# A change to a kernel

A Trainium2 kernel in Tile. Each change is traced through the code before it is run; then its result is given, and at the end why.

## The inputs

From the reference program:

~~~python
kernel_name = 'mk_gnn_preln_d1_gnn_r8_49c34e'
_drawn_inputs = setup_inputs
def setup_inputs(seed: int=0):
    np.random.seed(seed)
    _w = jnp.asarray
    def _rec_inputs():
        import jax
        import jax.numpy as jnp
        _gk = jax.random.key(seed)
        x = -0.000202 + 1 * jax.random.normal(jax.random.fold_in(_gk, 1), (12500, 128), jnp.float32)
        _s = jax.random.randint(jax.random.fold_in(_gk, 2), (200000,), 0, 12500, jnp.int32)
        _d = jax.random.randint(jax.random.fold_in(_gk, 3), (200000,), 0, 12500, jnp.int32)
        _loop = jnp.arange(12500, dtype=jnp.int32)
        src = jnp.concatenate([_s, _d, _loop])
        dst = jnp.concatenate([_d, _s, _loop])
        _o = jnp.argsort(dst, stable=True)
        src = src[_o]
        dst = dst[_o]
        edge_attr_64 = 0.000155561 + 1.00019 * jax.random.normal(jax.random.fold_in(_gk, 11), (412500, 64), jnp.float32)
        return (x, src, dst, edge_attr_64)
    x, src, dst, edge_attr_64 = _rec_inputs()
    def _L0_gnn_setup():
        import jax, jax.numpy as jnp
        import numpy as np
        N_NODES, N_EDGES = (6250, 75000)
        NODE_DIM, EDGE_DIM = (128, 64)
        H, HD = (4, 32)
        key = jax.random.key(seed)
        k = jax.random.split(key, 6)
        node_features = jax.random.normal(k[0], (N_NODES, NODE_DIM), jnp.float32)
        edge_indices = jax.random.randint(k[1], (2, N_EDGES), 0, N_NODES, jnp.int32)
        edge_features = jax.random.normal(k[2], (N_EDGES, EDGE_DIM), jnp.float32)
        W_node = jax.random.normal(k[3], (H * HD, NODE_DIM), jnp.float32) / np.sqrt(NODE_DIM).astype(np.float32)
        W_edge = jax.random.normal(k[4], (H * HD, EDGE_DIM), jnp.float32) / np.sqrt(EDGE_DIM).astype(np.float32)
        a = jax.random.normal(k[5], (H, 3 * HD), jnp.float32)
        return {'node_features': node_features, 'edge_indices': edge_indices, 'edge_features': edge_features, 'W_node': W_node, 'W_edge': W_edge, 'a': a}
    _L0_gnn_all = _L0_gnn_setup()
    _L0_gnn_in = {k: v for k, v in _L0_gnn_all.items() if k in ('W_node', 'W_edge', 'a')}
    del _L0_gnn_all
    return {'x': x, 'src': src, 'dst': dst, 'edge_attr_64': edge_attr_64, 'L0_gnn_W_node': _L0_gnn_in['W_node'], 'L0_gnn_W_edge': _L0_gnn_in['W_edge'], 'L0_gnn_a': _L0_gnn_in['a']}
def setup_inputs(seed=0):
    import zlib
    import numpy as np
    out = dict(_drawn_inputs(seed))
    spreads = {}
    factors = {}
    for name, (base, spread) in spreads.items():
        noise = np.random.default_rng([zlib.crc32(name.encode()), seed]).standard_normal(out[name].shape)
        drawn = base * np.exp(spread * noise) if base else spread * noise
        out[name] = jnp.asarray(drawn.astype(out[name].dtype))
    for name, factor in factors.items():
        out[name] = (out[name] * factor).astype(out[name].dtype)
    return out
~~~

## The kernel

This version passes the check below. Parts that the changes do not touch are left out, as marked.

~~~python
from contextlib import ExitStack
import concourse.bass as bass
import concourse.tile as tile
from concourse import mybir
from concourse.bass import ds
from concourse.masks import make_identity
from concourse._compat import with_exitstack
F32 = mybir.dt.float32
BF16 = mybir.dt.bfloat16
I32 = mybir.dt.int32
U8 = mybir.dt.uint8
AF = mybir.ActivationFunctionType
OP = mybir.AluOpType
AX = mybir.AxisListType
ENG = mybir.EngineType
P = 128
N = 12500
D = 128
E = 412500
K = 64
H = 4
HD = D // H
T = 7
CE = T * P
CT = 2 * T
NCH = -(-E // CE)
LAST = -(-(E - (NCH - 1) * CE) // P)
SB = 4
CB = 2 * SB - 1
NBT = -(-NCH // CB)
ALONE = 4
NSC = -(-(NCH + CB) // 2)
NC2 = NSC * 2
HALF = 4 * P
MB = 2
MC = MB * CB
W = 32
G = 4
RING = 3
AHEAD = 4
EARLY = 5
NB = -(-N // P)
NQ = NB * (P // W)
GB = 7
XB = 9
LOOSE = 2
RAW = (T * CB, 2 * XB)
XS = 3
R = 2 * SB * H
NQT = P // R
AW = HD + 3
HB = HD + 1
EROW = H * AW
ROW = EROW + H
SPLIT = 2 * AW
RUN = (G - 1) * ROW + SPLIT
BUF = max(CE, MC * 2 * AW, CB * H * AW)
BANKS = 2
BIG = 2.0**100
ROWSEMS = 8
WIDE = ROW * 4
NODE = H * 4
LEVELS = 5
RINGS = 8192
RL = 32
SPROWS = 112
FRONT = 64
ACTROWS = 80
EVERY = 2
EPS = 1e-5
def tiles_of(c):
    return 0 if c >= NCH else T if c < NCH - 1 else LAST
def rows_of(c, t):
    return min(P, E - c * CE - t * P)
def chunk_of(b):
    return min(b * CB, NCH)
def by_row(b):
    return (2 if b % EVERY == 0 and b < NBT - 1 else 1) if LOOSE < b < NBT else 0
def merges():
    pairs = [(b, b + MB - 1) for b in range(0, NBT - ALONE, MB)]
    return pairs + [(b, b) for b in range(len(pairs) * MB, NBT)]
def merge_of(b):
    return next((i, j) for i, j in merges() if i <= b <= j)
def chunks_of(first, last):
    return chunk_of(last + 1) - chunk_of(first)
def parts():
    got, b0 = [], 0
    for n in [GB] * (NB // GB - 1) + [GB // 2, GB - GB // 2]:
        last = (b0 + n) * P + 2 * W
        b = next((b for _, b in merges() if chunk_of(b + 1) * CE * N >= last * E), NBT - 1)
        got.append((b0, n, b if b0 + n < NB else NBT - 1))
        b0 += n
    return got
def groups_of(n):
    if n <= 4:
        return [(0, n, 0)]
    return [(0, 4, 0), (n - 4, 4, n - 4)]
# ... lines 98 to 110 left out
):
    nc = tc.nc
    NG = -(-NC2 // P)
    const = ctx.enter_context(tc.tile_pool(name="const", bufs=1))
    dram = ctx.enter_context(tc.tile_pool(name="dram", bufs=1, space=bass.MemoryType.DRAM))
    padded = dram.tile([NB * P + 1, ROW], F32, name="table")
    table = padded[:NB * P, :]
    table_b = padded.bitcast(U8).rearrange("n c -> (n c)")
    near = dram.tile([NB * P, H], F32, name="near")
    near_b = near.bitcast(U8).rearrange("n c -> (n c)")
    pens = dram.tile([NC2, CE + 1], F32, name="pens")
    ident = const.tile([P, P], F32, name="ident")
    make_identity(nc, ident)
    rsame = const.tile([P, W], F32, name="rsame")
    tsel = const.tile([P, P // W], F32, name="tsel")
    riota = const.tile([P, W], F32, name="riota")
    nc.gpsimd.iota(riota, pattern=[[1, W]], base=0, channel_multiplier=0,
                   allow_small_or_imprecise_dtypes=True)
    eps = const.tile([P, 1], F32, name="eps")
    nc.gpsimd.memset(eps, EPS)
    rcol = const.tile([P, 1], F32, name="rcol")
    pid_c = const.tile([P, 1], I32, name="pid_c")
    nc.gpsimd.iota(pid_c, pattern=[[0, 1]], base=0, channel_multiplier=1)
    floor = const.tile([P, NC2], F32, name="floor")
    acc = const.tile([P, NQ, AW], F32, name="acc")
    spared = [0]
    def spare(n):
        spared[0] += n
        return acc.rearrange("p q d -> p (q d)")[:, spared[0] - n:spared[0]]
    lastm = const.tile([P, NC2, 2], F32, name="lastm")
    new = const.tile([P, NC2], F32, name="new")
    shared = const.tile([P, NC2], I32, name="shared")
    q0 = shared[0:1, :]
    row_at = shared[P // 2:P // 2 + NBT - 2, :2 * P]
    least_b = const.tile([1, NC2], I32, name="least_b")
    wa3 = const.tile([P, SB, R], F32, name="wa3")
    ext = const.tile([P, NG, 2], F32, name="ext")
    base = const.tile([1, NC2], F32, name="base")
    bad = const.tile([1, NC2], F32, name="bad")
    left_row = bad[:, :NSC]
    logits = const.tile([P, T, R], F32, name="logits")
    nc.gpsimd.memset(logits, 0.0)
    pen_sb = const.tile([R, CE + 1], F32, name="pen_sb")
    nc.gpsimd.memset(pen_sb, 0.0)
    total = const.tile([1, 1], I32, name="total")
    lw = const.tile([P, CB, W * H], F32, name="lw")
    power = const.tile([P, LEVELS], I32, name="power")
    for k in range(LEVELS):
        nc.vector.memset(power[:, k:k + 1], W >> (k + 1))
    gate = const.tile([P, 1], F32, name="gate")
    carry_m = const.tile([P, 1], F32, name="carry_m")
    nc.gpsimd.memset(carry_m, 0.0)
    carry = const.tile([P, AW - 1], F32, name="carry")
    nc.gpsimd.memset(carry, 0.0)
    near_sems = [tc.alloc_semaphore(f"near{k}") for k in range(2)]
    near_done = [0, 0]
    late_sems, late_done = [tc.alloc_semaphore("late")], [0]
    row_sems = [tc.alloc_semaphore(f"rows{k}") for k in range(ROWSEMS)]
    row_done = [0] * ROWSEMS
    lone_sems = [tc.alloc_semaphore(f"lone{k}") for k in range(ROWSEMS)]
    lone_done = [0] * ROWSEMS
    indices = ctx.enter_context(tc.tile_pool(name="indices", bufs=AHEAD))
    opening = ctx.enter_context(tc.tile_pool(name="ring0", bufs=1))
    second = ctx.enter_context(tc.tile_pool(name="ring1", bufs=1))
    def index(b):
        t = indices.tile([P, CB, 2, T], I32, name="ends")
        nc.sync.dma_start(t.rearrange("p q w t -> p (q w t)"), ends[:, chunk_of(b) * 2 * T:(chunk_of(b) + CB) * 2 * T])
        return t
    with (
        tc.manual_schedule(),
        tc.tile_pool(name="prep3", bufs=2) as p3,
        tc.tile_pool(name="prep1", bufs=1) as p1,
        tc.tile_pool(name="prep2", bufs=2) as p2,
        tc.tile_pool(name="prep_ps1", bufs=1, space=bass.MemoryType.PSUM) as pp1,
        tc.tile_pool(name="prep_ps", bufs=2, space=bass.MemoryType.PSUM) as pps,
    ):
        early = [index(b) for b in range(2)]
        raw = [opening.tile([P, T * CB, ROW], F32, name="hs"), second.tile([P, T * CB, ROW], F32, name="hs")]
# ... lines 189 to 194 left out
        wn = p1.tile([P, D], F32, name="wn")
        nc.scalar.dma_start(wn, w_node)
        we = p1.tile([P, 2, K], F32, name="we")
        for s in range(2):
            nc.scalar.dma_start(we[:, s, :], w_edge)
        ac = p1.tile([P, 3], F32, name="ac")
        nc.scalar.dma_start(ac, a_col)
        first = p1.tile([P, 1], F32, name="first")
        nc.scalar.activation(first, eps, AF.Sqrt)
        pid = p1.tile([P, 1], I32, name="pid")
        nc.vector.tensor_copy(pid, pid_c)
        pr = p1.tile([P, 2], I32, name="pr")
        nc.vector.tensor_scalar(pr[:, 0:1], pid, W - 1, None, op0=OP.bitwise_and)
        nc.vector.tensor_scalar(pr[:, 1:2], pid, 5, None, op0=OP.arith_shift_right)
        prf = p1.tile([P, 2], F32, name="prf")
# ... lines 210 to 217 left out
        tn = p1.tile([P, NB, H], F32, name="tn")
        loaded = []
        def load_extents():
            for g in range(NG):
                n = min(P, NC2 - g * P)
                dch = p3.tile([P, XB, D], F32, name="xg", bufs=5).rearrange("p b d -> p (b d)")[:, :CE].bitcast(I32)
                nc.sync.dma_start(dch[:n, :], dstc[g * P:g * P + n, :])
                loaded.append(dch)
        def lines():
            t = p3.tile([P, XB, D], F32, name="xg", bufs=5).rearrange("p b d -> p (b d)")
            return t[:, :NC2], t[:, NC2:2 * NC2]
        def extent(g):
            n = min(P, NC2 - g * P)
            dch = loaded[g]
            pen = p3.tile([P, XB, ROW], F32, name="rows").rearrange("p b d -> p (b d)")[:, :CE + 1]
            rise = p3.tile([P, XB, D], F32, name="xg", bufs=5).rearrange("p b d -> p (b d)")[:, :CE - 1].bitcast(I32)
            nc.vector.memset(pen[:, ::CE], -BIG)
            nc.vector.tensor_tensor(rise[:n, :], dch[:n, 1:], dch[:n, :CE - 1], op=OP.subtract)
            nc.vector.tensor_scalar(pen[:n, 1:CE], rise[:n, :], 0.0, -BIG, op0=OP.not_equal, op1=OP.mult)
            nc.sync.dma_start(pens[g * P:g * P + n, :], pen[:n, :])
            nc.vector.tensor_reduce(ext[:n, g, 0:1], dch[:n, :], AX.X, OP.min)
            nc.vector.tensor_reduce(ext[:n, g, 1:2], rise[:n, :], AX.X, OP.min)
# ... lines 240 to 243 left out
        def load_rows(b0, n):
# ... lines 245 to 249 left out
            else:
                full = min(n, (N - b0 * P) // P)
                s.x = p3.tile([P, XB, D], F32, name="xg", bufs=5)
# ... lines 253 to 258 left out
            s.stats = p2.tile([P, XB, 2, 3], F32, name="stats", bufs=5)
# ... lines 260 to 265 left out
        def measure(u):
            s = u.s
            for i in range(u.i0, u.i0 + u.m):
                nc.vector.bn_stats(s.stats[:, i, :, :].rearrange("p a b -> p (a b)"), s.x[:, i, :])
            if u is not s.units[-1]:
                return
            n = s.n
            tot = p2.tile([P, XB, 2], F32, name="tot", bufs=5)
            nc.vector.tensor_tensor(tot[:, :n, :], s.stats[:, :n, 0, 1:], s.stats[:, :n, 1, 1:], op=OP.add)
            dif = p2.tile([P, XB], F32, name="dif", bufs=5)
# ... lines 276 to 280 left out
        def root(s):
            n = s.n
            s.rstd = p2.tile([P, XB], F32, name="rstd", bufs=5)
            nc.scalar.activation(s.rstd[:, :n], s.var, AF.Sqrt, bias=eps, scale=1.0 / D)
            rooted.append(s)
        def deviate(s):
            n = s.n
            nc.vector.reciprocal(s.rstd[:, :n], s.rstd[:, :n])
            s.shift = p2.tile([P, XB], F32, name="shift", bufs=5)
            nc.vector.scalar_tensor_tensor(s.shift[:, :n], s.mean2, -0.5, s.rstd[:, :n], op0=OP.mult, op1=OP.mult)
        def normalize(u):
            s = u.s
            u.hn = p2.tile([P, XS, D], F32, name="hn", bufs=3)
            for i in range(u.m):
                k = slice(u.i0 + i, u.i0 + i + 1)
                if i == XS - 1 and u.i0 < 2 * XS:
                    nc.vector.tensor_scalar(u.hn[:, i, :], s.x[:, k, :].rearrange("p b d -> p (b d)"),
                                            s.rstd[:, k], s.shift[:, k], op0=OP.mult, op1=OP.add)
                else:
                    nc.scalar.activation(u.hn[:, i, :], s.x[:, k, :].rearrange("p b d -> p (b d)"), AF.Identity,
                                         scale=s.rstd[:, k], bias=s.shift[:, k])
        def turn(u):
            pt = pps.tile([P, XS, P], F32, name="pt")
            for i in range(u.m):
                nc.tensor.transpose(pt[:, i, :], u.hn[:, i, :], ident)
            u.pt = pt
        def keep_turned(u):
            u.hT = p2.tile([P, XS, P], F32, name="hT", bufs=3)
            nc.vector.tensor_scalar(u.hT[:, :u.m, :], u.pt[:, :u.m, :], 0.0, None, op0=OP.max)
        def project(u):
            u.ph = pps.tile([P, XS, ROW], F32, name="ph")
            for i in range(u.m):
                nc.tensor.matmul(u.ph[:, i, :], u.hT[:, i, :], wall, start=True, stop=True)
        def keep_rows(u):
            s = u.s
            if u is s.units[0] and not s.raw:
                s.rows = p3.tile([P, XB, ROW], F32, name="rows")
            rows = s.rows[:, u.i0:u.i0 + u.m, :]
            nc.scalar.copy(rows, u.ph[:, :u.m, :])
            nc.vector.memset(rows[:, :, :EROW].rearrange("p b (h k) -> p b h k", h=H)[:, :, :, HD:HD + 2], 1.0)
            return s if u is s.units[-1] and not s.raw else None
        def write(s):
            nc.scalar.dma_start(table[s.b0 * P:(s.b0 + s.n) * P, :].rearrange("(b p) c -> p b c", p=P),
                                s.rows[:, :s.n, :])
            nc.vector.tensor_copy(tn[:, s.b0:s.b0 + s.n, :], s.rows[:, :s.n, EROW:])
        def keep_near():
            pn = pp1.tile([NB, H, P], F32, name="pn")
            for h in range(H):
                nc.tensor.transpose(pn[:, h, :], tn[:, :, h], ident)
            turned = p1.tile([NB, P, H], F32, name="turned")
            nc.scalar.copy(turned.rearrange("b p h -> b h p"), pn)
            nc.sync.dma_start(near.rearrange("(b p) h -> b (p h)", p=P), turned.rearrange("b p h -> b (p h)"))
# ... lines 333 to 336 left out
        def load_next():
            if len(groups) < len(sizes):
                s = load_rows(starts[len(groups)], sizes[len(groups)])
                groups.append(s)
                units.extend(s.units)
# ... lines 342 to 352 left out
        a_diag = p1.tile([P, 3, H], F32, name="a_diag")
        nc.vector.tensor_tensor(a_diag, ac[:, :, None].to_broadcast([P, 3, H]),
                                tsel[:, None, :].to_broadcast([P, 3, H]), op=OP.mult)
        pw = pp1.tile([P, D], F32, name="pw")
# ... lines 357 to 359 left out
        pa = pp1.tile([P, 2 * H], F32, name="pw")
# ... lines 361 to 363 left out
        def edge_matrix():
            pe = pp1.tile([P, H], F32, name="pw")
            nc.tensor.matmul(pe, we.rearrange("p s k -> p (s k)"), a_diag[:, 2, :], start=True, stop=True)
            for s in range(2):
                for j in range(SB - s):
                    at = (2 * j + s) * H
                    nc.vector.tensor_copy(wa3[s * K:(s + 1) * K, j, at:at + H], pe[s * K:(s + 1) * K, :])
        def chunk_ranges():
# ... lines 372 to 375 left out
            pb = [pp1.tile([P, NC2], F32, name=f"pb{k}") for k in range(2)]
# ... lines 377 to 422 left out
        while k < len(units):
# ... lines 424 to 435 left out
            if k + 2 < len(units):
                turn(units[k + 2])
                u = units[k + 2]
                if u is u.s.units[-1]:
                    load_next()
            full = keep_rows(units[k]) if 0 <= k else None
            for _ in range(1 if k < whole - 4 else 3):
                if done < min(k + ahead + 1, len(units)) and (done < whole or k >= whole - 4):
                    measure(units[done])
                    done += 1
# ... lines 446 to 459 left out
    work = stack.enter_context(tc.tile_pool(name="work", bufs=1))
    rings = [opening, second, stack.enter_context(tc.tile_pool(name="ring2", bufs=1))]
    ps = stack.enter_context(tc.tile_pool(name="ps", bufs=1, space=bass.MemoryType.PSUM))
    bank = ps.tile([P, T * R + W + GB * 4 + MC * 2 + (LEVELS - 1) * T * CB], F32, name="exr")
# ... lines 464 to 468 left out
    z_ps = ps.tile([2 * R, CE], F32, name="z")
    nc.scalar.copy(rows_ps, riota)
    hot = work.tile([P, T, CB, W], F32, name="hot")
    away = work.tile([P, CB * T], I32, name="away")
    odd = work.tile([P, CB * T], I32, name="odd")
    pick = work.tile([P, T, CB, W * H // 2], F32, name="pick")
    class Batch:
        pass
    def load(s):
        c0 = s.c0
        s.eft = work.tile([P, SB, CE], F32, name="eft")
        full = CB // 2
        nc.sync.dma_start(s.eft[:, :full, :], ef[c0 * K:c0 * K + full * P, :].rearrange("(j p) e -> p j e", p=P))
        nc.sync.dma_start(s.eft[:K, full, :], ef[c0 * K + full * P:(c0 + CB) * K, :])
    def load_near(s):
        _, at = nc.values_load_multi_w_load_instructions(
            least_b[0:1, s.c0:s.c0 + s.chunks], engines=[ENG.SP], min_val=0, max_val=(NB * P - W) * NODE,
            skip_runtime_bounds_check_because="a dst is at most N, and N + W at most NB * P")
        for i, v in enumerate(at):
            by_itself(nc.sync.dma_start(
                lw[:, i, :].bitcast(U8),
                near_b[ds(v, W * NODE)].rearrange("(o c) -> o c", o=1).to_broadcast([P, W * NODE])),
                f"near{s.b}", near_sems, near_done, s.b % 2)
    def spread(s):
        landed(nc.scalar, f"near{s.b}", near_sems, near_done, s.b % 2, lw[:, :, :])
        n = W * H // 2
        nc.scalar.copy(pick[:, :, :s.chunks, :], lw[:, None, :s.chunks, :n].to_broadcast([P, T, s.chunks, n]))
    def choose(s):
# ... lines 497 to 502 left out
        for k in range(LEVELS):
            n = W * H >> (k + 1)
            bit = (bits_ps[:, k, :] if k < LEVELS - 1 else odd).rearrange("p (q t) -> p t q", t=T)[:, :, :s.chunks]
            if k:
                more = pick[:, :, :s.chunks, n:2 * n]
            else:
                more = lw[:, None, :s.chunks, n:].to_broadcast([P, T, s.chunks, n])
            nc.vector.copy_predicated(pick[:, :, :s.chunks, :n], bit[:, :, :, None].to_broadcast([P, T, s.chunks, n]), more)
    def open_rows(s):
        s.hs = raw[s.b] if s.b < 2 else rings[s.b % RING].tile([P, T * CB, ROW], F32, name="hs")
        s.left = P * by_row(s.b)
    def clear_rows(s):
        s.tiles = []
        for t in range(T):
            for q in range(s.chunks):
                if t >= tiles_of(s.c0 + q) or rows_of(s.c0 + q, t) < P:
                    nc.vector.memset(s.hs[:, t * CB + q, :], 0.0)
                if t < tiles_of(s.c0 + q) and t * CB + q >= (RAW[s.b] if s.b < 2 else by_row(s.b)):
                    s.tiles.append((t, q))
    def gather(s, behind=None):
        if behind is not None:
            hold = nc.gpsimd.memset(gate, 0.0)
            tc.add_manual_dep(hold.ins, behind.ins.name,
                              mybir.DependencyInfo(mybir.DependencyClass.Sync, mybir.DependencyReason.DATA))
        for t, q in s.tiles:
            n = rows_of(s.c0 + q, t)
            load = nc.gpsimd.indirect_dma_start(
                out=s.hs[:n, t * CB + q, :], out_offset=None, in_=table[:, :],
                in_offset=bass.IndirectOffsetOnAxis(ap=s.ends[:n, q, 0, t:t + 1], axis=0))
            if s.b == NBT - 1 and t >= EARLY:
                by_itself(load, "late", late_sems, late_done, 0)
            else:
                by_itself(load, f"rows{s.b}", row_sems, row_done, s.b % ROWSEMS)
    def by_itself(load, group, sems, done, k):
        load.then_inc(sems[k], 16)
        done[k] += 16
        tc.add_to_no_dep_group(group, load.ins)
        tc.no_tile_sem_insts.add(load.ins.name)
    def row_by_row(s, engine, kind, n):
        last = s.left
        s.left = max(0, last - n)
        some = last - s.left
        while last > s.left:
            first = max(s.left, last - RL, (last - 1) // P * P)
            _, at = nc.values_load_multi_w_load_instructions(
                row_at[s.b - 2:s.b - 1, first:last], engines=[kind], min_val=0, max_val=(NB * P - 1) * WIDE,
                skip_runtime_bounds_check_because="a src is below N, and N at most NB * P")
            for i, v in enumerate(at, first):
                by_itself(engine.dma_start(s.hs[i % P:i % P + 1, i // P, :].bitcast(U8),
                                           table_b[ds(v, WIDE)].rearrange("(o c) -> o c", o=1)),
                          f"lone{s.b}", lone_sems, lone_done, s.b % ROWSEMS)
            last = first
        return n - some
    def landed(engine, group, sems, done, k, *what):
        wait = engine.wait_ge(sems[k], done[k], synchronizes=[engine.lower_ap(w) for w in what])
        tc.declare_no_dep(wait.ins, group=group, reason="the semaphore counts these loads")
        tc.declare_fence(wait.ins, group=group)
    def load_pen(s):
        s.pen = pen_sb
        rows = pens[s.c0:s.c0 + CB, :]
        nc.sync.dma_start(s.pen[:CB * H, :], rows[:, None, :].to_broadcast([CB, H, CE + 1]))
    def own_half(s, product):
        tc.add_to_no_dep_group(f"z{s.b}", product.ins)
        return product
    def on_half(s, step):
        tc.declare_no_dep(step.ins, group=f"z{s.b + 1}", reason="the next batch has the other 32 partitions")
        tc.add_manual_dep(step.ins, s.made.ins.name, mybir.DependencyInfo(mybir.DependencyClass.Sync, mybir.DependencyReason.DATA))
    def begin(s):
        s.z = z_ps[s.b % 2 * R:(s.b % 2 + 1) * R, :]
        for part in (slice(0, HALF), slice(HALF, CE)):
            for j in range(SB):
                n = P if 2 * j + 1 < CB else K
                s.made = own_half(s, nc.tensor.matmul(s.z[:, part], wa3[:n, j, :], s.eft[:n, j, part],
                                                      start=(j == 0), stop=(j == SB - 1)))
    def mark(s):
        s.hot = hot
        if s.b == NBT - 1:
            s.hot = work.tile([P, SB, CE], F32, name="eft").rearrange("p j e -> p (j e)")[
                :, :T * CB * W].rearrange("p (t q r) -> p t q r", q=CB, r=W)
        dk = work.tile([P, CB * T], I32, name="dk")
        dst = s.ends[:, :, 1, :]
        nc.vector.tensor_scalar(dk.rearrange("p (q t) -> p q t", t=T), dst, W - 1, None, op0=OP.bitwise_and)
        key = work.tile([P, CB * T], F32, name="key")
# ... lines 586 to 593 left out
    def weigh(s, before):
        if s.b:
            landed(nc.vector, f"rows{s.b}", row_sems, row_done, s.b % ROWSEMS,
                   s.hs[:, RAW[1] if s.b == 1 else by_row(s.b):EARLY * CB if s.b == NBT - 1 else T * CB, :],
                   *([s.ends[:, :, :, :]] if s.b < NBT - 1 else []))
        if by_row(s.b):
            landed(nc.vector, f"lone{s.b}", lone_sems, lone_done, s.b % ROWSEMS, s.hs[:, :by_row(s.b), :])
        zst = work.tile([P, T, R], F32, name="zst")
        att = work.tile([P, BUF], F32, name="a")[:R, :CE]
        up = ps.tile([P, BANKS * 512], F32, name="up")[:R, :CE]
        own = s.hs[:, :, :EROW].rearrange("p (t q) (h k) -> p t q h k", t=T, h=H)[:, :, :s.chunks, :, AW - 1]
        def grouped(what, g):
            return what.rearrange("r (t g i) -> r g t i", g=NQT, i=R)[:, g, :, :]
        for t0, t1 in ((0, EARLY), (EARLY, T)) if s.b == NBT - 1 else ((0, T),):
            if t0:
                landed(nc.vector, "late", late_sems, late_done, 0, s.hs[:, EARLY * CB:, :], s.ends[:, :, :, :])
            e0, e1 = t0 * P, t1 * P
            nc.vector.tensor_tensor(logits[:, t0:t1, :s.chunks * H].rearrange("p t (q h) -> p t q h", h=H),
                                    own[:, t0:t1], pick[:, t0:t1, :s.chunks, :H], op=OP.add)
            nc.vector.transpose(zst[:, t0:t1, :].rearrange("p t i -> p (t i)"),
                                logits[:, t0:t1, :].rearrange("p t i -> p (t i)"))
            for g in range(NQT):
                on_half(s, nc.vector.tensor_tensor(grouped(att, g)[:, t0:t1, :], grouped(s.z, g)[:, t0:t1, :],
                                                   zst[g * R:(g + 1) * R, t0:t1, :], op=OP.add))
            z = s.z[:, e0:e1]
            on_half(s, nc.vector.scalar_tensor_tensor(z, att[:, e0:e1], 0.2, att[:, e0:e1], op0=OP.mult, op1=OP.max))
            if before:
                collect(before, 0)
            on_half(s, nc.vector.tensor_tensor_scan(up[:, e0:e1], s.pen[:, e0:e1], z, up[:, e0 - 1:e0] if e0 else 0.0,
                                                    op0=OP.add, op1=OP.max))
        m = work.tile([P, BUF], F32, name="m")[:R, :CE]
        nc.vector.tensor_tensor_scan(m[:, ::-1], s.pen[:, CE:0:-1], up[:, ::-1], 0.0, op0=OP.add, op1=OP.max)
        on_half(s, nc.vector.tensor_tensor(att, s.z, m, op=OP.subtract))
        both = work.tile([P, 2, T, R], F32, name="both")
        for g in range(NQT):
            nc.scalar.activation(both[g * R:(g + 1) * R, 0, :, :], grouped(att, g), AF.Exp)
        if before:
            collect(before, 1)
        for g in range(NQT):
            nc.vector.scalar_tensor_tensor(both[g * R:(g + 1) * R, 1, :, :], grouped(s.pen[:, 1:], g), -1.0 / BIG,
                                           grouped(m, g), op0=OP.mult, op1=OP.mult)
        nc.vector.transpose(ex_ps.rearrange("p t r -> p (t r)"), both[:, 0, :, :].rearrange("p t r -> p (t r)"))
        nc.vector.transpose(zst.rearrange("p t r -> p (t r)"), both[:, 1, :, :].rearrange("p t r -> p (t r)"))
        nc.vector.tensor_copy(own, zst[:, :, :s.chunks * H].rearrange("p t (q h) -> p t q h", h=H))
    def scatter(s):
        by_chunk = s.hs[:, :, :EROW].rearrange("p (t q) k -> p q t k", q=CB)
        flat = s.hs.rearrange("p i c -> p (i c)")
        s.sums = []
        if s.chunks < CB:
            scatter_few(s, by_chunk)
            return
        for g in range(2):
            for q in range(G * g, min(G * (g + 1), s.chunks)):
                rows = by_chunk[:, q, :, :].rearrange("p t (h k) -> p t h k", h=H)[:, :, :, :HB]
                nc.vector.tensor_tensor(
                    rows, rows, ex_ps[:, :, q * H:(q + 1) * H, None].to_broadcast([P, T, H, HB]), op=OP.mult)
            q0 = g * (G - 1)
            pa = ps.tile([P, RUN], F32, name="pa", bufs=3)
            s.sums.append(pa)
            for t in range(T):
                at = (t * CB + q0) * ROW + g * SPLIT
                scattered[s.b] = nc.tensor.matmul(pa, s.hot[:, t, q0:q0 + G, :].rearrange("p q r -> p (q r)"), flat[:, at:at + RUN],
                                 start=(t == 0), stop=(t == T - 1))
    def scatter_few(s, by_chunk):
        for q in range(s.chunks):
# ... lines 659 to 661 left out
            if q % G == 0:
                pa = ps.tile([P, RUN], F32, name="pa", bufs=3)
# ... lines 664 to 670 left out
    def collect(s, g):
        pa = s.sums[g]
        step = G - 1 if s.chunks == CB else G
        first, last = merge_of(s.b)
        if s.b == first and g == 0:
            n = chunks_of(first, last)
            if s.b < NBT - 1:
                r = work.tile([P, AW * (MC + 1)], F32, name="r")
            else:
                r = pick.rearrange("p t q n -> p (t q n)")
            merged[first] = r[:, :AW * (n + 1)].rearrange("p (d c) -> p d c", d=AW)
        for q in range(g * step, min(g * step + G, s.chunks)):
            at = 1 + s.c0 - chunk_of(first) + q
            row = (q - g * step) * W
            for h in range(H):
                k = (q - g * (G - 1)) * ROW + h * AW - g * SPLIT
                if s.chunks < CB:
                    k = h * AW
                if k < 0 or k + AW > RUN:
                    continue
                to = merged[first][h * W:(h + 1) * W, :, at]
                nc.scalar.copy(to, pa[row:row + W, k:k + AW])
    def merge(c0, n, r):
        flat = (AW - 1) * (n + 1)
        f = ps.tile([P, BANKS * 512], F32, name="up")[:, :flat].rearrange("p (d c) -> p d c", d=AW - 1)
        nc.vector.memset(f[:, :, 0], 0.0)
        m = r[:, AW - 1, 1:n + 1]
        run = work.tile([P, MC + 1], F32, name="run")
        nc.vector.tensor_copy(run[:, 0:1], carry_m)
        mc = work.tile([P, MC], F32, name="mc")
# ... lines 701 to 704 left out
        dif = work.tile([P, 2, MC], F32, name="dif")
# ... lines 706 to 709 left out
        scale = work.tile([P, MC], F32, name="scale")
# ... lines 711 to 715 left out
        val = work.tile([P, CE], F32, name="up")[:, :flat].rearrange("p (d c) -> p d c", d=AW - 1)
# ... lines 717 to 720 left out
        put = work.tile([P, BUF], F32, name="a")[:, :MC * 2 * AW].rearrange("p (c j d) -> p c j d", c=MC, j=2)
# ... lines 722 to 736 left out
    def load_chunks(g):
        n = min(P, NC2 - g * P)
        dch = work.tile([P, CE], I32, name="up")
        nc.sync.dma_start(dch[:n, :], dstc[g * P:g * P + n, :])
        return dch[:n, :]
    def highest(g, dch):
        n = min(P, NC2 - g * P)
        nc.vector.memset(ext[:, g, 1:2], 0.0)
        nc.vector.tensor_reduce(ext[:n, g, 1:2], dch, AX.X, OP.max)
    def count_windows():
        far = work.tile([P, NG], I32, name="far")
        nc.vector.tensor_tensor(far, ext[:, :, 1], ext[:, :, 0], op=OP.subtract)
        nc.vector.tensor_scalar(far, far, 5, None, op0=OP.arith_shift_right)
        more = work.tile([P, NG], F32, name="more")
        nc.vector.tensor_copy(more, far)
        row = ps.tile([P, RUN], F32, name="pa", bufs=3)[:1, :NC2]
        for g in range(NG):
            n = min(P, NC2 - g * P)
            nc.tensor.matmul(row[:, g * P:g * P + n], more[:n, g:g + 1], ident[:n, :n], start=True, stop=True)
        return row
    def add_windows(row):
        both = work.tile([1, NC2], F32, name="both")
# ... lines 759 to 761 left out
        sum_f = work.tile([1, 1], F32, name="sum_f")
        nc.vector.tensor_reduce(sum_f, left_row, AX.X, OP.add)
        need = work.tile([P, CE], F32, name="up")[0:1, :NC2]
        nc.vector.memset(need, 0.0)
        for b0, n, b in parts():
            c = chunk_of(b + 1)
            if c < NCH:
                nc.vector.memset(need[:, c:c + 1], float((b0 + n) * (P // W)))
        nc.vector.tensor_tensor(both, q0, need, op=OP.is_lt)
        more_f = work.tile([1, 1], F32, name="more_f")
        nc.vector.tensor_reduce(more_f, both, AX.X, OP.add)
        nc.vector.tensor_scalar(more_f, more_f, 1.0, None, op0=OP.min)
        nc.vector.tensor_tensor(total, more_f, sum_f, op=OP.max)
    held_x = {}
    def load_part(pool, b0, n):
        full = min(n, (N - b0 * P) // P)
        xg = pool.tile([P, GB, D], F32, name="xg")
        nc.sync.dma_start(xg[:, :full, :], x[b0 * P:(b0 + full) * P, :].rearrange("(b p) d -> p b d", p=P))
        if full < n:
            nc.vector.memset(xg[:, full, :], 0.0)
            nc.sync.dma_start(xg[:N - (b0 + full) * P, full, :], x[(b0 + full) * P:N, :])
        return xg
    def finish(pool, psum, tag, em, b0, n, by_act=False):
        q = slice(b0 * 4, (b0 + n) * 4)
        full = min(n, (N - b0 * P) // P)
        left = N - (b0 + full) * P
        xg = held_x.pop(b0, None)
        if xg is None:
            xg = load_part(pool, b0, n)
        em = em[:, :n * 4]
        nc.scalar.activation(em, acc[:, q, AW - 1], AF.Exp, scale=-1.0)
        rest = pool.tile([P, GB * 4], F32, name="rest")[:, :n * 4]
# ... lines 794 to 797 left out
        wgt = pool.tile([P, BUF], F32, name="a")[:, :GB * 4 * HD].rearrange("p (q d) -> p q d", d=HD)
# ... lines 799 to 801 left out
        po = psum.tile([P, 2, 512], F32, name=tag)[:, :, :2 * GB * HD].rearrange("p k (h b d) -> p k h b d", h=2, d=HD)
# ... lines 803 to 813 left out
        def store():
            nc.sync.dma_start(out[b0 * P:(b0 + full) * P, :].rearrange("(b p) d -> p b d", p=P), xg[:, :full, :])
            if full < n:
                nc.scalar.dma_start(out[(b0 + full) * P:N, :], xg[:left, full, :])
# ... lines 818 to 833 left out
    def rows_late(s):
# ... lines 835 to 838 left out
        both = ps.tile([P, BANKS * 512], F32, name="up")
        more = ps.tile([P, RUN], F32, name="pa", bufs=3)
        turned = {}
        for u in range(n // XS + 1):
            if u * XS < n:
                hn = spare(XS * D).rearrange("p (i d) -> p i d", d=D)
                for i in range(XS):
                    k = slice(u * XS + i, u * XS + i + 1)
                    if i == XS - 1:
                        nc.vector.tensor_scalar(hn[:, i, :], s.x[:, k, :].rearrange("p b d -> p (b d)"),
                                                s.rstd[:, k], shift[:, k], op0=OP.mult, op1=OP.add)
                    else:
                        nc.scalar.activation(hn[:, i, :], s.x[:, k, :].rearrange("p b d -> p (b d)"), AF.Identity,
                                             scale=s.rstd[:, k], bias=shift[:, k])
                pt = (more if u % 2 else both)[:, :XS * P]
                for i in range(XS):
                    nc.tensor.transpose(pt[:, i * P:(i + 1) * P], hn[:, i, :], ident)
                turned[u] = spare(XS * P)
                nc.vector.tensor_scalar(turned[u], pt, 0.0, None, op0=OP.max)
            if u:
# ... lines 859 to 863 left out
                nc.vector.memset(rows[:, :, :EROW].rearrange("p b (h k) -> p b h k", h=H)[:, :, :, HD:HD + 2], 1.0)
    batches = {}
    def batch(b):
        if b not in batches:
            s = batches[b] = Batch()
            s.b = b
            s.c0 = chunk_of(b)
            s.chunks = chunk_of(b + 1) - s.c0
        return batches[b]
    stores = []
    def close(s, now):
        first, last = merge_of(s.b)
        if s.b != last:
            return
        merge(chunk_of(first), chunks_of(first, last), merged.pop(first))
        for b0, n, behind in parts():
            if behind == last:
                stores.append(finish(work, ps, "up", em_ps, b0, n, now + 1 < NBT))
    with tc.manual_schedule():
        for k in range(AHEAD):
            batch(k).ends = early[k]
        load_near(batch(0))
        batch(0).hs = raw[0]
        load_pen(batch(0))
        load(batch(0))
        open_rows(batch(1))
        clear_rows(batch(1))
        gather(batch(1))
        begin(batch(0))
        load(batch(1))
        spread(batch(0))
        choose(batch(0))
        begin(batch(1))
        measure_late(batch(1))
        for b in range(NBT - 1):
            s = batch(b)
            batches.pop(b - 2, None)
            before = batches[b - 1] if 1 <= b else None
            if AHEAD <= b + 3 < NBT:
                batch(b + 3).ends = index(b + 3)
            front = 0
            if b:
                front = FRONT - row_by_row(batch(b + 1), nc.sync, ENG.SP, FRONT)
            load_near(batch(b + 1))
            if before and merge_of(b - 1)[1] == b - 1:
                for b0, n, behind in parts():
                    if behind == b - 1 and not held_x:
                        held_x[b0] = load_part(work, b0, n)
            if b:
                gather(batch(b + 1), scattered.get(b - 2))
            if b + 2 < NBT:
                load(batch(b + 2))
            if b + 2 < NBT:
                open_rows(batch(b + 2))
            if b:
                more = max(SPROWS - front, batch(b + 1).left)
                more = row_by_row(batch(b + 1), nc.sync, ENG.SP, more)
                if b + 2 < NBT:
                    row_by_row(batch(b + 2), nc.sync, ENG.SP, min(more, max(0, batch(b + 2).left - ACTROWS)))
            weigh(s, before)
            load_pen(batch(b + 1))
            mark(s)
            for store in stores:
                store()
            stores.clear()
            if b == 4 + NG:
                add_windows(counts)
            scatter(s)
            if b == 0:
                rows_late(batch(1))
            spread(batch(b + 1))
            if before:
                close(before, b)
            dch = load_chunks(b - 2) if 0 <= b - 2 < NG else None
            choose(batch(b + 1))
            if dch is not None:
                highest(b - 2, dch)
            if b == NBT - 2:
                mark(batch(b + 1))
            if b + 2 < NBT:
                begin(batch(b + 2))
            if b == 2 + NG:
                counts = count_windows()
            if b == 1:
                nc.scalar.copy(acc.rearrange("p q d -> p (q d)"), carry_m.to_broadcast([P, NQ * AW]))
            if b + 2 < NBT:
                clear_rows(batch(b + 2))
                row_by_row(batch(b + 2), nc.scalar, ENG.Activation, ACTROWS)
        s, before = batch(NBT - 1), batch(NBT - 2)
        for store in stores:
            store()
        stores.clear()
        for b0, n, behind in parts():
            if behind == s.b:
                held_x[b0] = load_part(work, b0, n)
        for g in range(2):
            collect(before, g)
        weigh(s, None)
        scatter(s)
        close(before, NBT - 2)
        for g in range(2):
            collect(s, g)
        close(s, NBT - 1)
        for store in stores:
            store()
    stack.close()
    stack = ctx.enter_context(ExitStack())
    work = stack.enter_context(tc.tile_pool(name="rest", bufs=1))
    ps = stack.enter_context(tc.tile_pool(name="rest_ps", bufs=1, space=bass.MemoryType.PSUM))
    def window():
        down = work.tile([1, NSC], F32, name="down")
        nc.gpsimd.iota(down, pattern=[[-1, NSC]], base=NSC, channel_multiplier=0,
                       allow_small_or_imprecise_dtypes=True)
        neg_big = work.tile([P, 1], F32, name="neg_big")
        nc.vector.memset(neg_big, -BIG)
        ones = work.tile([1, P], F32, name="ones")
        nc.vector.memset(ones, 1.0)
        rsum = work.tile([P, P // W, W], F32, name="rsum")
        nc.vector.tensor_copy(rsum, rsame[:, None, :].to_broadcast([P, P // W, W]))
        tn = work.tile([P, NB, H], F32, name="tn")
        nc.sync.dma_start(tn, table[:, EROW:].rearrange("(b p) h -> p b h", p=P))
        tq = work.tile([P, NQ], F32, name="tq")
        for s in range(P // W):
            ptn = ps.tile([P, NB], F32, name="pz")
# ... lines 988 to 992 left out
        hit = work.tile([1, NSC], F32, name="hit")
        nc.vector.scalar_tensor_tensor(hit, left_row, 0.0, down, op0=OP.is_gt, op1=OP.mult)
        first = work.tile([1, 1], F32, name="first")
        nc.vector.tensor_reduce(first, hit, AX.X, OP.max)
        sel = work.tile([1, NSC], F32, name="sel")
        nc.vector.tensor_scalar(sel, down, first, None, op0=OP.is_equal)
        got = work.tile([1, 3], F32, name="got")
# ... lines 1000 to 1004 left out
        start = work.tile([1, 2], F32, name="start")
        nc.vector.scalar_tensor_tensor(start, got[:, 0:1].to_broadcast([1, 2]), float(W), got[:, 1:3],
                                       op0=OP.mult, op1=OP.add)
        none = work.tile([1, 1], F32, name="none")
        nc.vector.tensor_scalar(none, first, 0.0, 1e6, op0=OP.is_equal, op1=OP.mult)
        nc.vector.tensor_scalar(start, start, none, None, op0=OP.add)
        vals = work.tile([1, 3], I32, name="vals")
        nc.vector.tensor_scalar(first, first, -1.0, float(NSC), op0=OP.mult, op1=OP.add)
        nc.vector.tensor_scalar(vals[:, 0:1], first, float(NSC - 1), None, op0=OP.min)
        low = work.tile([1, 2], F32, name="low")
# ... lines 1015 to 1020 left out
        eft = work.tile([P, CE], F32, name="eft")
        nc.sync.dma_start(eft, ef.rearrange("(s p) e -> s p e", p=P)[ds(sc, 1), :, :].rearrange("o p e -> p (o e)"))
        by_step = ends.rearrange("p (s c w t) -> p s c w t", c=2, w=2, t=T)
        src_w = work.tile([P, CT], I32, name="src_w")
        dw = work.tile([P, CT], I32, name="dst_w")
# ... lines 1026 to 1028 left out
        hs = work.tile([P, CT, ROW], F32, name="hs")
# ... lines 1030 to 1034 left out
        pst = ps.tile([P, 2], F32, name="pz")
        nc.tensor.matmul(pst, ones, start, start=True, stop=True)
        stc = work.tile([P, 2], F32, name="stc")
        nc.vector.tensor_copy(stc, pst)
        rel = work.tile([P, 2, T], F32, name="rel")
        nc.vector.tensor_tensor(rel, dw.rearrange("p (c t) -> p c t", c=2),
                                stc[:, :, None].to_broadcast([P, 2, T]), op=OP.subtract)
        far = work.tile([P, 2, T], F32, name="far")
# ... lines 1043 to 1046 left out
        key_w = work.tile([P, CT], F32, name="key_w")
        nc.vector.tensor_tensor(key_w, far.rearrange("p c t -> p (c t)"), dw, op=OP.add)
        sti = work.tile([P, 2], I32, name="sti")
        nc.vector.tensor_copy(sti, stc)
        nc.vector.tensor_scalar(sti, sti, W - 1, None, op0=OP.bitwise_and)
        rem = work.tile([P, 2], F32, name="rem")
        nc.vector.tensor_copy(rem, sti)
        mask = work.tile([P, 2, 2], F32, name="mask")
        nc.vector.tensor_scalar(mask[:, :, 0], rem, rcol, None, op0=OP.is_le)
        nc.vector.tensor_scalar(mask[:, :, 1], rem, rcol, None, op0=OP.is_gt)
        hmask = work.tile([P, 2, H, 2], F32, name="hmask")
        nc.vector.tensor_tensor(hmask, mask[:, :, None, :].to_broadcast([P, 2, H, 2]),
                                tsel[:, None, :, None].to_broadcast([P, 2, H, 2]), op=OP.mult)
        hot = work.tile([P, CT, W], F32, name="hot")
        nc.vector.tensor_tensor(hot, riota[:, None, :].to_broadcast([P, CT, W]),
                                key_w[:, :, None].to_broadcast([P, CT, W]), op=OP.is_equal)
        pen = work.tile([P, CT, W], F32, name="pen")
        nc.scalar.activation(pen, hot, AF.Identity, scale=BIG, bias=neg_big)
        pz = ps.tile([P, CE], F32, name="pz2")
        for part in (slice(0, HALF), slice(HALF, CE)):
            nc.tensor.matmul(pz[:W, part], wa3[:, 0, :], eft[:, part], start=True, stop=True)
        ze = work.tile([W, CE], F32, name="ze")
        nc.vector.tensor_copy(ze, pz[:W, :])
        pzt = ps.tile([P, T, W], F32, name="pz")
        for t in range(T):
            nc.tensor.transpose(pzt[:, t, :], ze[:, t * P:(t + 1) * P], ident[:W, :W])
        z = work.tile([P, CT, H], F32, name="z")
# ... lines 1074 to 1078 left out
        pt = ps.tile([P, 4, P], F32, name="pt")
# ... lines 1080 to 1082 left out
        hot_t = work.tile([P, 4, P], F32, name="hot_t")
        nc.scalar.copy(hot_t, pt)
        fade = work.tile([P, 2, 2], F32, name="fade")
        d = work.tile([P, 2, 2, H, 2], F32, name="d")
        for c in range(2):
            g = work.tile([P, T, H, W], F32, name="g")
# ... lines 1089 to 1091 left out
            pg = ps.tile([P, T * P], F32, name="pg")
            for i in range(T):
                nc.tensor.transpose(pg[:, i * P:(i + 1) * P], g[:, i, :, :].rearrange("p h r -> p (h r)"), ident)
            zmax = work.tile([P, 1], F32, name="zmax")
# ... lines 1096 to 1098 left out
            u = work.tile([P, 2], F32, name="u")
            nc.vector.scalar_tensor_tensor(u, tt, zmax, mask[:, c, :], op0=OP.add, op1=OP.mult)
            tm = work.tile([P, 2, 2], F32, name="tm")
# ... lines 1102 to 1108 left out
        dr = work.tile([P, 2, 2 * H], F32, name="dr")
        nc.vector.tensor_reduce(dr, d.rearrange("p c k h j -> p c (k h) j"), AX.X, OP.add)
        pe = ps.tile([P, CT + 2, 2 * H], F32, name="pe")
# ... lines 1112 to 1114 left out
        bd = work.tile([P, 2, 4, 2 * H], F32, name="bd")
        nc.vector.tensor_tensor(bd, ptm[:, :, None, :].to_broadcast([P, 2, 4, 2 * H]),
                                tsel[:, None, :, None].to_broadcast([P, 2, 4, 2 * H]), op=OP.mult)
        for i, (c, f, w, u) in enumerate(groups):
            end = groups[i + 1][1] if i + 1 < len(groups) and groups[i + 1][0] == c else T
            nc.tensor.matmul(pe[:, c * T + f:c * T + end, :].rearrange("p t k -> p (t k)"),
                             hot_t[:w * W, i, :], bd[:w * W, c, :end - f, :].rearrange("p t k -> p (t k)"),
                             start=True, stop=True)
        att = work.tile([P, CT, H], F32, name="att")
# ... lines 1124 to 1129 left out
        pa = ps.tile([P, 2, H * AW], F32, name="pa")
        pas = work.tile([P, 2, H * AW], F32, name="pas")
        t2 = ps.tile([P, 2, AW], F32, name="pt")
# ... lines 1133 to 1145 left out
        for c in range(2):
            cols = acc[:, ds(q[c], 2), :AW - 1]
            t3 = work.tile([P, 2, AW - 1], F32, name="t3")
# ... lines 1149 to 1153 left out
        rest = work.tile([1, 1], F32, name="left")
        nc.vector.tensor_reduce(rest, left_row, AX.X, OP.max)
        done = work.tile([1, 1], I32, name="done")
        nc.vector.tensor_scalar(done, rest, 0.0, None, op0=OP.is_le)
        rounds = nc.values_load(done[0:1, 0:1], min_val=0, max_val=1)
        with tc.For_i(0, rounds, 1):
            for b0 in range(0, NB, GB):
                finish(work, ps, "pg", ps.tile([P, GB * 4], F32, name="pz"), b0, min(GB, NB - b0))()
# ... lines 1162 to 1164 left out
def kernel(x, src, dst, edge_attr_64, L0_gnn_W_node, L0_gnn_W_edge, L0_gnn_a):
# ... lines 1166 to 1168 left out
    def padded(v, fill):
        full = np.full((NC2 * CE,) + v.shape[1:], fill, v.dtype)
        full[:E] = v
        return full
# ... lines 1173 to 1175 left out
    arrays = {
# ... lines 1177 to 1179 left out
        "lone": np.ascontiguousarray(
            s[2 * CB:NBT * CB].reshape(NBT - 2, CB, T, P)[:, :2, 0, :]).reshape(NBT - 2, 2 * P),
        "dstc": d.reshape(NC2, CE),
        "ef": np.ascontiguousarray(f).reshape(NC2 * K, CE),
# ... lines 1184 to 1189 left out
    args = [nc.dram_tensor(f"in_{k}", v.shape, mybir.dt.from_np(v.dtype), kind="ExternalInput").ap()
            for k, v in arrays.items()]
    args.append(nc.dram_tensor("out_0", (N, D), F32, kind="ExternalOutput").ap())
# ... lines 1193 to 1197 left out
~~~

## The check

Each version is built for the chip and then run in the instruction-level simulator with its race detector on. The run must end, and the outputs must be finite and agree with the reference within bounds. A version can fail by a data race, a semaphore race, a deadlock, NaN or inf, wrong values, a read of memory that it has not written, or a refusal by the build. The simulator fills memory that was never written with NaN and refuses most reads of bytes that still belong to an earlier tile. Tile gives a tile its slot at its first write; tiles of one tag take their slots in the order in which the code first writes them, while other ready work may be reordered; a deadlock over slots is found when the kernel is built.

## Change 1, to the kernel above

~~~diff
--- before.py
+++ after.py
@@ -898,17 +898,17 @@
         for b in range(NBT - 1):
             s = batch(b)
             batches.pop(b - 2, None)
-            before = batches[b - 1] if 1 <= b else None
+            before = batches[b - 1] if 1 <= b <= NBT - ALONE else None
+            soon = b >= NBT - ALONE
             if AHEAD <= b + 3 < NBT:
                 batch(b + 3).ends = index(b + 3)
             front = 0
             if b:
                 front = FRONT - row_by_row(batch(b + 1), nc.sync, ENG.SP, FRONT)
             load_near(batch(b + 1))
-            if before and merge_of(b - 1)[1] == b - 1:
-                for b0, n, behind in parts():
-                    if behind == b - 1 and not held_x:
-                        held_x[b0] = load_part(work, b0, n)
+            for b0, n, behind in parts():
+                if (before and behind == b - 1 or soon and behind == b) and not held_x:
+                    held_x[b0] = load_part(work, b0, n)
             if b:
                 gather(batch(b + 1), scattered.get(b - 2))
             if b + 2 < NBT:
@@ -946,21 +946,22 @@
                 counts = count_windows()
             if b == 1:
                 nc.scalar.copy(acc.rearrange("p q d -> p (q d)"), carry_m.to_broadcast([P, NQ * AW]))
+            if soon:
+                for g in range(2):
+                    collect(s, g)
+                close(s, b)
             if b + 2 < NBT:
                 clear_rows(batch(b + 2))
                 row_by_row(batch(b + 2), nc.scalar, ENG.Activation, ACTROWS)
-        s, before = batch(NBT - 1), batch(NBT - 2)
+        s = batch(NBT - 1)
         for store in stores:
             store()
         stores.clear()
         for b0, n, behind in parts():
             if behind == s.b:
                 held_x[b0] = load_part(work, b0, n)
-        for g in range(2):
-            collect(before, g)
         weigh(s, None)
         scatter(s)
-        close(before, NBT - 2)
         for g in range(2):
             collect(s, g)
         close(s, NBT - 1)
~~~

### Trace

1. The diff, in order.
 - `before` becomes None for b above NBT - ALONE.
 - `soon` is new, and true from NBT - ALONE on.
 - The early `load_part` block (tag `xg` of pool `work`, dict `held_x`) drops its merge-end test and also loads when `soon and behind == b`.
 - A new block after `begin`/`count_windows` does `collect(s, 0)`, `collect(s, 1)`, `close(s, b)` (tags `r`, `pa`, `up`, `a`, and `stores`).
 - The tail loses the `before` assignment, its two `collect` calls and `close(before, NBT - 2)`.

2. Constants. NCH = ceil(412500/896) = 461. CB = 7, so NBT = 66, and NBT - ALONE = 62. `merges()` gives (0,1) … (60,61), then (62,62), (63,63), (64,64), (65,65). The loop runs b = 0..64, so `soon` holds for 62, 63 and 64.

3. Is every batch collected and closed exactly once? For b = 1..61 nothing changes. At b = 62, `before` is batch 61: `weigh` collects both halves and `close(before, 62)` merges (60,61). The new block then collects and closes 62. At b = 63 and 64 `before` is None, so `weigh` collects nothing and the new block handles batch b. The tail handles 65. No batch is lost or repeated, and the merge order stays 61, 62, 63, 64, 65, so `carry_m` and `carry` see the same sequence.

4. Do `merged` and tag `r` (bufs 1) hold? At b = 62, `collect(s, 0)` creates `merged[62]` after `merge(..., merged.pop(60))` was written, so the old `r` has had its last read. At 63 and 64 each new `r` follows the previous `close`. Batch 65 uses `pick` through the `else` branch, after `weigh` read `pick`. This closes.

5. Is there a slot problem in PSUM tag `pa` (bufs 3)? `scatter(62)` writes two tiles after batch 61's two were read in `weigh(62, before)`. Batch 62's two are read by `collect` before `scatter(63)`. The lifetimes only shorten. `collect` uses `nc.scalar.copy` from PSUM to SBUF, which ScalarE may do; the matmul-to-copy dependency is on an ordinary Tile tile, tracked by Tile. The added copies stand after the ScalarE copies of `spread(batch(b + 1))`, which touch `pick` and not `r`. No explicit `wait_ge` went with the removed tail lines.

6. Now the loads of `xg`, which need `parts()`. NB = 98; the sizes are thirteen 7s, then 3 and 4. The test is chunk_of(b+1) >= last * 33/896, with last = end*128 + 64. Part k of the sevens needs 33k + 2.36 chunks.
 - k = 1: 35.36 chunks, so b + 1 >= 6, merge end 5.
 - k = 2: 68.36, merge end 9.
 - k = 7: 233.36, merge end 33.
 - k = 12: 398.36, merge end 57.
 - k = 13 (b0 = 84): 431.36, b + 1 >= 62, merge end 61.
 - b0 = 91, n = 3: last = 12096, 445.5 chunks, b + 1 >= 64, merge end 63.
 - b0 = 94, n = 4: reaches NB, so 65.
 Nothing falls behind 62 or 64.

7. First and middle trips. For part 1, the load is at b = 6, `finish` in `close(before, 6)`, and `store()` in iteration 7 after `mark(s)`. The next load is at b = 10. One slot (`work` has bufs=1 and `xg = pool.tile([P, GB, D], F32, name="xg")` overrides nothing) suffices. Dropping the merge-end test changes nothing, because every `behind` is a merge end.

8. Last trips. At b = 62, `before and behind == b - 1` matches 61: `held_x[84] = load_part(work, 84, 7)`. `close(before, 62)` calls `finish`, which does `held_x.pop(b0, None)` and returns `store`, appended to `stores`. That store reads the same tile: `nc.sync.dma_start(out[...], xg[:, :full, :])`. The new `close(s, 62)` has no part. So iteration 62 ends with `held_x` empty and the store for b0 = 84 still not issued.

9. Is that store issued before the next `xg` is written? At b = 63, `soon and behind == b` matches 63 and `not held_x` is true, so `held_x[91] = load_part(work, 91, 3)` runs near the top of the iteration. Its first write is `nc.sync.dma_start(xg[:, :full, :], ...)`. The only `for store in stores: store()` of the iteration comes later, after `weigh`, `load_pen` and `mark`. So the write that needs the slot precedes, in code order and on the same sync queue, the read that must end before the slot is free.

10. Can anything release the slot earlier? A tile is released only after all its accessors, and the store of part 84 is one. The load of part 91 needs that release; the store stands behind the load in the SP stream. The block is under `with tc.manual_schedule():`, so the written order is the one at hand. Moreover `weigh(63)` to `mark(63)` lie between the two. Load waits for store and store for load: a cycle over the single `xg` slot.

11. Did the earlier version meet it? There part 84 is loaded at 62 and stored in 63, part 91 is loaded at 64, and the tail issues the pending stores before loading part 94. Each store precedes the next load. The change moves the load of part 91 one iteration forward, above the store loop, and leaves the store of part 84 in place.

12. Remaining places. At b = 63 `close(s, 63)` would finish part 91, and its store would come in iteration 64; the tail load of part 94 would come after that, so no second inversion. `by_act` is true for now = 62..64, as `now + 1 < NBT`. `mark(batch(65))` at b = 64 takes `eft` after `begin(65)` was issued in iteration 63, unchanged. No tile is added, so no space sum is needed. Lines of `merge` and `finish` are left out, but the printed `store` reads `xg` and is deferred by `stores`.

13. Weighing. Collection order, `r`, `pa` and the carries hold. The `xg` slot is asked for in iteration 63 before its former owner's last read is issued, independently of timing. The forecast is a deadlock over that slot, most likely found while the kernel is built.

Verdict before the run: it deadlocks (chance of passing: 7 in 100).

### Result

The version deadlocked.

~~~text
DeadlockException: Deadlock detected!
Tile xg_58234 (needed by I-58235, InstDMACopy from kernel.py::779) is waiting for a slot of tag 'xg' (without tag= or offset=, a tile's tag is its name) of pool 'work' (bufs=1); all of that tag's slots are held by xg_57003.
If the tiles on a line above must be live at the same time, raise bufs= for their tag or give some of them another tag.
  line 1194, in kernel: with tile.TileContext(nc) as tc:
~~~

## Trying a fix

Steps 9 and 10 found it: xg_58234, refused at its DMA in load_part, is part 91's tile at b = 63; xg_57003, holding the only slot, is part 84's, whose store still waits in stores. The pending stores must be issued before that load, as the tail already does.

~~~diff
--- before.py
+++ after.py
@@ -909,4 +909,7 @@
             for b0, n, behind in parts():
                 if (before and behind == b - 1 or soon and behind == b) and not held_x:
+                    for store in stores:
+                        store()
+                    stores.clear()
                     held_x[b0] = load_part(work, b0, n)
             if b:
~~~

At b = 63 the store of part 84 now precedes the load of part 91, and needs only work written in iteration 62. Clearing stores prevents a second issue. Other loads in the loop find stores empty; part 91 is stored at b = 64, before the tail load. No space is added. The remaining risk is a fault hidden by the build stop, in the earlier collects or the left-out lines of merge and finish. Chance of passing: 85 in 100.

The patched version passed the check.

The run confirms that issuing part 84's store before part 91's load removes the deadlock, and that no further fault shows in the check; the patched version was not run on a chip. The patch cures the fault for the check and keeps the early load. On the sync queue, `load(batch(b + 2))` at b = 63 now stands behind that store. Loading part 91 below the store loop, still before `close(s, 63)`, would give the same order of store and load.

## Why change 1 failed

The deciding rule comes from the stated slot rule: a new `xg` in pool `work` (bufs=1) gets no slot while the old tile has an access left, and a deferred `store` is such an access. Before the change, part 91's load stood at the top of iteration 64, after the store loop of iteration 63 had issued part 84's store. That order of store before load protected the single slot.

On a chip. The build stops while the instructions are being ordered, so no program exists and nothing reaches a chip.

The trace in hindsight. Steps 8 to 10 decided it, and they hold. The part table of step 6 (84 behind 61, 91 behind 63, 94 behind 65) recounts the same. The result settles the doubt about when the deadlock is found: the build reports it. The left-out lines of `finish` did not matter to the fault, since the printed `store` reads `xg`. The trace's clearing of `r`, `pa` and the merge order is supported by the patched version, which keeps that collection order and passes.

To carry over. When a prefetch into a bufs=1 tag is moved earlier under a manual schedule, find the last access to the previous tile, deferred stores included, and check that it is issued before the prefetch's first write.
